# A change to a kernel

A Trainium2 kernel in Tile for eight cores. Each change is traced through the code before it is run; then its result is given, and at the end why.

## The inputs

From the reference program:

~~~python
kernel_name = 'mk_conv_preact_d2_conv_nhwc64_f3f681'
_drawn_inputs = setup_float32
def setup_float32(seed: int = 0):
    np.random.seed(seed)
    _w = jnp.asarray
    def _rec_inputs():
        import jax
        import jax.numpy as jnp
        _gk = jax.random.key(0)
        x = -0.000125 + 0.9999 * jax.random.normal(jax.random.fold_in(_gk, 1), (8, 256, 256, 64), jnp.float32)
        return x
    x = _rec_inputs()
    def _L0_conv_setup():
        import jax, jax.numpy as jnp
        import numpy as np
        N, R, C_IN, C_OUT, MODES = (8, 256, 64, 64, 16)
        key = jax.random.key(0)
        k1, k2, k3, k4, k5 = jax.random.split(key, 5)
        std = 1.0 / (C_IN * C_OUT) * np.sqrt(2.0)
        return {'X': jax.random.normal(k1, (N, R, R, C_IN), dtype=jnp.float32), 'W_res': jax.random.normal(k2, (C_IN, C_OUT), dtype=jnp.float32) / np.sqrt(C_IN), 'b_res': jax.random.normal(k3, (C_OUT,), dtype=jnp.float32) * 0.01, 'fw0': jax.random.normal(k4, (C_IN, C_OUT, MODES, MODES, 2), dtype=jnp.float32) * std, 'fw1': jax.random.normal(k5, (C_IN, C_OUT, MODES, MODES, 2), dtype=jnp.float32) * std}
    _L0_conv_all = _L0_conv_setup()
    _L0_conv_in = {k: v for k, v in _L0_conv_all.items() if k in ('W_res', 'b_res', 'fw0', 'fw1', )}
    del _L0_conv_all
    def _L1_conv_setup():
        import jax, jax.numpy as jnp
        import numpy as np
        M0F, M0B, M1 = (16, 16, 17)
        key = jax.random.key(0)
        k1, k2, k3 = jax.random.split(key, 3)
        X = jax.random.normal(k1, (16, 128, 128, 64), dtype=jnp.float32)
        kernel_re = jax.random.uniform(k2, (32, 17, 64, 64), dtype=jnp.float32)
        kernel_im = jax.random.uniform(k3, (32, 17, 64, 64), dtype=jnp.float32)
        return {'X': X, 'kernel_re': kernel_re, 'kernel_im': kernel_im}
    _L1_conv_all = _L1_conv_setup()
    _L1_conv_in = {k: v for k, v in _L1_conv_all.items() if k in ('kernel_re', 'kernel_im', )}
    del _L1_conv_all
    return {
        "x": x,
        "L0_conv_W_res": _L0_conv_in["W_res"],
        "L0_conv_b_res": _L0_conv_in["b_res"],
        "L0_conv_fw0": _L0_conv_in["fw0"],
        "L0_conv_fw1": _L0_conv_in["fw1"],
        "L1_conv_kernel_re": _L1_conv_in["kernel_re"],
        "L1_conv_kernel_im": _L1_conv_in["kernel_im"],
    }
def setup_float32(seed=0):
    import zlib
    import numpy as np
    out = dict(_drawn_inputs(seed))
    spreads = {}
    factors = {'L0_conv_b_res': 8.0, 'L0_conv_fw0': 64.0, 'L0_conv_fw1': 64.0}
    for name, (base, spread) in spreads.items():
        noise = np.random.default_rng([zlib.crc32(name.encode()), seed]).standard_normal(out[name].shape)
        drawn = base * np.exp(spread * noise) if base else spread * noise
        out[name] = jnp.asarray(drawn.astype(out[name].dtype))
    for name, factor in factors.items():
        out[name] = (out[name] * factor).astype(out[name].dtype)
    return out
def setup_inputs():
    return {k: jnp.asarray(v).astype(jnp.bfloat16) for k, v in setup_float32(0).items()}
~~~

## The kernel

This version passes the check below.

~~~python
import numpy as np
import ml_dtypes
from concourse import mybir, bass
from concourse.libnrt import PhysicalAddress, get_dma_mask_from_physical, logical_to_physical_core_id
G8 = [list(range(8))]
BF = mybir.dt.bfloat16
F32 = mybir.dt.float32
I32 = mybir.dt.int32
NLAND = 3
ALU = mybir.AluOpType
ACT = mybir.ActivationFunctionType
TH = 2.0 * np.pi / 256.0
NK = 17
POS = [ky // 2 if ky % 2 == 0 else 9 + ky // 2 for ky in range(NK)]
N_TOT = 65536.0
def input_shard_spec():
    e = ("core_a", "core_b", "hbm")
    return {
        "x": ("core_a", ("core_b", "hbm"), None, None),
        "L0_conv_fw0": (None, None, e, None, None),
        "L0_conv_fw1": (None, None, e, None, None),
        "L1_conv_kernel_re": (e, None, None, None),
        "L1_conv_kernel_im": (e, None, None, None),
    }
def _consts():
    p = np.arange(128)
    wp = np.arange(128)
    ky = np.arange(NK)
    g = np.zeros((128, 2, 3, NK))
    for wh in range(2):
        ph = TH * np.outer(wh * 128 + wp, ky)
        g[:, wh, 0] = np.sin(ph)
        g[:, wh, 1] = np.cos(ph)
        g[:, wh, 2] = -np.sin(ph)
    g2 = np.zeros((128, 128))
    for k in range(NK):
        al = (1.0 if k == 0 else 2.0) / N_TOT
        g2[2 * POS[k]] = al * np.cos(TH * k * wp)
        g2[2 * POS[k] + 1] = -al * np.sin(TH * k * wp)
    eye = np.eye(64)
    z = np.zeros((64, 64))
    mI = np.eye(128)
    mT = np.block([[z, -eye], [eye, z]])
    mD = np.block([[eye, z], [z, -eye]])
    mS = np.block([[z, eye], [eye, z]])
    sh = np.concatenate([g.reshape(128, -1), g2, mI, mT.T, mD.T, mS.T], axis=1)
    cores = []
    fcores = []
    for r in range(8):
        q, grp = r % 4, r // 4
        h = p // 2
        wh = p % 2
        H = 64 * q + h
        f1 = np.zeros((128, 2, NK, 2))
        for k in range(NK):
            for w_ in range(2):
                m = (wh == w_)
                f1[m, w_, k, 0] = np.cos(TH * k * H[m])
                f1[m, w_, k, 1] = np.sin(TH * k * H[m])
        inv = []
        for layer in range(2):
            I1 = np.zeros((128, 128))
            for par in range(2):
                sg = np.where((wh == 1) & (par == 1), -1.0, 1.0)
                for d in range(8):
                    for s in range(4):
                        if layer == 0:
                            kx = [2 * d, 2 * d + 1, 2 * d - 16, 2 * d - 15][s]
                        else:
                            e = 4 * d + s
                            kx = e if e < 16 else e - 32
                        row = par * 64 + (d * 4 + s) * 2
                        I1[row] = sg * np.cos(TH * kx * H)
                        I1[row + 1] = -sg * np.sin(TH * kx * H)
            inv.append(I1)
        a1 = (mI.T, mT.T) if r < 4 else (mD.T, mS.T)
        cores.append(np.concatenate([f1.reshape(128, -1), inv[0], inv[1], a1[0], a1[1]], axis=1))
        f = np.zeros((128, 8))
        f[:, grp] = 1.0
        if r == 0:
            f[:64, 2:4] = -N_TOT
            f[64:, 4:6] = -N_TOT
            f[:, 6] = N_TOT
        fcores.append(f)
    pm = ((p[:, None] % 64) // 2 == (p[None, :] % 64) // 2) / 131072.0
    sgn = np.where(p % 2 == 1, -1.0, 1.0).reshape(128, 1)
    fsh = np.concatenate([pm, np.eye(128), sgn], axis=1)
    bf = ml_dtypes.bfloat16
    return (sh.astype(bf), np.concatenate(cores, 0).astype(bf),
            fsh.astype(np.float32), np.concatenate(fcores, 0).astype(np.float32))
def kernel(tc, ins, outs):
    nc = tc.nc
    x, out = ins["x"], outs[0]
    c_sh, c_co, c_fs, c_fc = _consts()
    d_sh = nc.inline_tensor(c_sh, name="c_sh")
    d_co = nc.inline_tensor(c_co, name="c_co")
    d_fs = nc.inline_tensor(c_fs, name="c_fs")
    d_fc = nc.inline_tensor(c_fc, name="c_fc")
    from contextlib import ExitStack
    with ExitStack() as es:
        sb = es.enter_context(tc.sbuf_pool(name="sb", bufs=1))
        xp = es.enter_context(tc.sbuf_pool(name="xp", bufs=3))
        X = [None] * 4
        sh = sb.tile([128, c_sh.shape[1]], BF, name="sh")
        co = sb.tile([128, c_co.shape[1]], BF, name="co")
        fs = sb.tile([128, c_fs.shape[1]], F32, name="fs")
        fc = sb.tile([128, c_fc.shape[1]], F32, name="fc")
        Gm = sh[:, 0:102].rearrange("p (a f) -> p a f", a=2)
        G2 = sh[0:34, 102:230]
        cI, cT, cD, cS = [sh[:, 230 + 128 * i:230 + 128 * (i + 1)] for i in range(4)]
        F1 = co[:, 0:68]
        I1 = [co[:, 68 + 128 * i:68 + 128 * (i + 1)] for i in range(2)]
        L1m = [co[:, 324 + 128 * i:324 + 128 * (i + 1)] for i in range(2)]
        Pm = fs[:, 0:128]
        idf = fs[:, 128:256]
        sgn = fs[0:34, 256:257]
        gmask = fc[:, 0:2]
        dcm = fc[:, 2:6].rearrange("p (t s) -> p t s", t=2)
        ident = cI
        zz = sb.tile([128, 512], BF, name="zz")
        nc.vector.memset(zz[:], 0.0)
        nc.scalar.dma_start(out=sh[:], in_=d_sh[:, :])
        X[0] = xp.tile([128, 128, 64], BF, name="X", tag="X")
        x0src = x[0].rearrange("h (a w) c -> (h a) w c", a=2)
        for i in range(4):
            nc.sync.dma_start(out=X[0][:, 32 * i:32 * i + 32, :], in_=x0src[:, 32 * i:32 * i + 32, :])
        pid_a = nc.scalar.partition_id()
        pid = nc.sync.partition_id()
        nc.scalar.dma_start(out=co[:], in_=d_co[bass.ds(pid_a * 128, 128), :])
        nc.scalar.dma_start(out=fs[:], in_=d_fs[:, :])
        nc.scalar.dma_start(out=fc[:], in_=d_fc[bass.ds(pid_a * 128, 128), :])
        Wp0 = sb.tile([128, 2, NK, 2, 64], BF, name="Wp0")
        KT = sb.tile([128, 2, NK, 2, 64], BF, name="KT")
        Wb = sb.tile([65, 128], BF, name="Wb")
        Wd = sb.tile([128, 2, 64], BF, name="Wd")
        dcr = sb.tile([65, 8], BF, name="dcr")
        Zr = sb.tile([34, 2, 8, 4, 2, 64], BF, name="Zr")
        wk = es.enter_context(tc.sbuf_pool(name="wk", bufs=1))
        wk2 = es.enter_context(tc.sbuf_pool(name="wk2", bufs=2))
        sm = es.enter_context(tc.psum_pool(name="sm", bufs=6))
        gpp = es.enter_context(tc.psum_pool(name="gpp", bufs=1))
        dmp = gpp.tile([128, 512], F32, name="dmp", tag="dmp")
        es.enter_context(tc.manual_schedule())
        NOSYNC = mybir.DependencyInfo(mybir.DependencyClass.Sync, mybir.DependencyReason.DATA)
        gate = {}
        def xload(u, dep=None, parts=range(4)):
            src = x[u].rearrange("h (a w) c -> (h a) w c", a=2)
            for i in parts:
                d = nc.sync.dma_start(out=X[u][:, 32 * i:32 * i + 32, :], in_=src[:, 32 * i:32 * i + 32, :])
                if dep is not None:
                    tc.add_manual_dep(d.ins, dep.ins.name, NOSYNC, reason="gate")
        def evac(i, o, a):
            if i % 2:
                nc.vector.tensor_copy(o, a)
            else:
                nc.scalar.copy(o, a)
        def fl(ap):
            return ap.rearrange("p a b -> p (a b)")
        wsb_es = ExitStack()
        wsb = wsb_es.enter_context(tc.sbuf_pool(name="wsb", bufs=1))
        wt = {}
        def wload():
            nc.sync.dma_start(out=Wb[0:64, 0:64], in_=ins["L0_conv_W_res"][:, :])
            nc.sync.dma_start(out=Wb[64:65, 0:64], in_=ins["L0_conv_b_res"].rearrange("(a c) -> a c", a=1))
            nc.sync.dma_start(out=Wd[0:64, 0, :], in_=ins["L0_conv_W_res"][:, :])
            nc.sync.dma_start(out=Wd[64:128, 1, :], in_=ins["L0_conv_W_res"][:, :])
            for a in range(2):
                Nt = wsb.tile([128, 4100], BF, name="Nt%d" % a)
                wt[a] = Nt
                src = ins["L0_conv_fw%d" % a].rearrange("i o j k r -> i (o j k r)")
                nc.sync.dma_start(out=Nt[0:64, 1:4097], in_=src)
                nc.sync.dma_start(out=Nt[64:128, 0:4096], in_=src)
            Kn = wsb.tile([128, 2 * NK, 2, 64], BF, name="Kn")
            wt["K"] = Kn
            for ri, nm in enumerate(("re", "im")):
                kv = ins["L1_conv_kernel_" + nm].rearrange("(a b) y i j -> b i a y j", a=2)
                for b in range(2):
                    for a in range(2):
                        nc.sync.dma_start(out=Kn[64 * b:64 * b + 64, a * NK:(a + 1) * NK, ri, :], in_=kv[b, :, a])
        def wrepack():
            nc.vector.memset(Wp0[:, :, 16], 0.0)
            nc.vector.memset(dcr[:], 0.0)
            nc.vector.tensor_copy(dcr[64:65, 0:2], fc[64:65, 6:7].to_broadcast([1, 2]))
            for a in range(2):
                v = wt[a][:, 1:4097].rearrange("p (o j k r) -> p o j k r", o=64, j=2, k=16)[:, :, :, :, 0]
                for j in range(2):
                    (nc.vector.tensor_copy if a else nc.scalar.copy)(Wp0[:, a, 0:16, j, :].rearrange("p k o -> p o k"), v[:, :, j, :])
        def wprep():
            yield ("wait", 20.0)
            KTv = KT[:].rearrange("p a k b i -> p (a k) (b i)")
            for n0 in range(0, 34, 8):
                nn = min(8, 34 - n0)
                pt = sm.tile([128, 8, 128], BF, name="pt", tag="sm")
                for n in range(nn):
                    nc.tensor.transpose(pt[:, n, :], wt["K"][:, n0 + n, :, :].rearrange("p r j -> p (r j)"), ident)
                evac(n0 // 8, KTv[:, n0:n0 + nn, :], pt[:, 0:nn, :])
                yield ("pe", 0.6)
            wsb_es.close()
            gate["land"] = es.enter_context(tc.sbuf_pool(name="lp", bufs=NLAND))
        def gram(u, gp, t):
            for j in range(8):
                i = 8 * t + j
                ch = fl(X[u][:, 2 * i:2 * i + 2, :])
                nc.tensor.matmul(gp[:], ch, ch, start=(i == 0), stop=(i == 63))
        def xtr(u, xT, t):
            pt = sm.tile([128, 8, 128], BF, name="xtp", tag="sm")
            for j in range(8):
                i = 8 * t + j
                nc.tensor.transpose(pt[:, j, :], fl(X[u][:, 2 * i:2 * i + 2, :]), ident)
            evac(t, xT[:, 8 * t:8 * t + 8, :], pt[:])
        def fwd(u, layer, gp):
            Xu = X[u]
            yield ("acq", "A")
            A = wk2.tile([128, 68, 64], BF, name="A", tag="A")
            st = wk2.tile([128, 2], F32, name="st", tag="st")
            for i, c0 in enumerate(range(0, 64, 7)):
                n = min(7, 64 - c0)
                ps = sm.tile([128, 7, 68], F32, name="fps", tag="sm")
                for o_ in range(n):
                    nc.tensor.matmul(ps[:, o_, :], Xu[:, :, c0 + o_], F1, start=True, stop=True)
                evac(i, A[:, :, c0:c0 + n], ps[:, 0:n, :].rearrange("p c j -> p j c"))
                if c0 == 0:
                    gj = wk.tile([128, 128], F32, name="gj", tag="gj")
                    nc.vector.scalar_tensor_tensor(gj[:], gp[:], 1.0, idf, ALU.mult, ALU.mult, accum_out=st[:, 1:2])
                yield ("pe", 0.068 * n)
            yield ("rel", "G")
            yield ("wait", 0.7)
            S1 = wk2.tile([128, 8, 104], F32, name="S1", tag="S1")
            S1v = S1[:, :, 0:102].bitcast(BF).rearrange("p d (j f) -> p d j f", j=4)
            for t in range(2):
                pp = sm.tile([128, 9, 51], F32, name="pp", tag="sm")
                for k in range(9):
                    for wh in range(2):
                        j = wh * 34 + 2 * (8 * t + k)
                        nc.tensor.matmul(pp[:, k, :], fl(A[:, j:j + 2, :]), Gm[:, wh, :], start=(wh == 0), stop=(wh == 1))
                cp = nc.scalar.copy if t else nc.vector.tensor_copy
                if t == 0:
                    nc.vector.tensor_copy(st[:, 0:1], pp[:, 0, 17:18])
                    nc.vector.tensor_copy(S1[:, :, 102:104], st[:].unsqueeze(1).to_broadcast([128, 8, 2]))
                if layer == 0:
                    d0, e0 = (4 * t, 4 - 4 * t)
                    cp(S1v[:, d0:d0 + 4, 0:2, :].rearrange("p d j f -> p d (j f)"), pp[:, 0:8, :].rearrange("p (d j) f -> p d (j f)", j=2))
                    cp(S1v[:, e0:e0 + 4, 2:4, :], pp[:, 8:0:-1, :].rearrange("p (d j) f -> p d j f", j=2))
                else:
                    d0, e0 = (2 * t, 6 - 2 * t)
                    cp(S1v[:, d0:d0 + 2, :, :].rearrange("p d j f -> p d (j f)"), pp[:, 0:8, :].rearrange("p (d j) f -> p d (j f)", j=4))
                    cp(S1v[:, e0:e0 + 2, :, :], pp[:, 8:0:-1, :].rearrange("p (d j) f -> p d j f", j=4))
                yield ("pe", 0.6)
            yield ("rel", "A")
            yield ("acq", "R")
            R = wk2.tile([128, 8, 104], F32, name="R", tag="R")
            with tc.collective(replica_groups=G8, shared_outs=[R[:]], sems=1) as cc:
                (recv,) = cc.sems
                inc = cc.remote_dma_broadcast_einops(R[:], S1[:], remote_sem=recv, rearrange="R p S f -> S p R f")
                w = cc.wait_inc(recv, inc, acquire=[R[:]])
            gate[("R", u, layer)] = (R, w)
        def rsqrt(y, v):
            bits = wk.tile([128, 2], I32, name="bits", tag="bits")
            t = wk.tile([128, 2], F32, name="nt", tag="nt")
            hv = wk.tile([128, 2], F32, name="hv", tag="hv")
            nc.vector.tensor_scalar(bits[:], v[:].bitcast(I32), 1, None, ALU.logical_shift_right)
            nc.vector.tensor_scalar(y[:].bitcast(I32), bits[:], -1, 0x5F3759DF, ALU.mult, ALU.add)
            nc.vector.tensor_scalar(hv[:], v[:], -0.5, None, ALU.mult)
            for _ in range(2):
                nc.vector.tensor_tensor(t[:], y[:], y[:], ALU.mult)
                nc.vector.tensor_tensor(t[:], t[:], hv[:], ALU.mult)
                nc.vector.scalar_tensor_tensor(y[:], t[:], 1.5, y[:], ALU.add, ALU.mult)
        def mix(u, layer):
            R, _ = gate[("R", u, layer)]
            stp = sm.tile([128, 8, 2], F32, name="stp", tag="sm")
            nc.tensor.matmul(stp[:], Pm, R[:, :, 102:104], start=True, stop=True)
            ms = wk.tile([128, 2, 2], F32, name="ms", tag="ms")
            v = wk.tile([128, 2], F32, name="v", tag="v")
            r_ = wk.tile([128, 2], F32, name="r_", tag="r_")
            ng = wk.tile([128, 2, 2], F32, name="ng", tag="ng")
            nc.vector.tensor_reduce(ms[:], stp[:].rearrange("p (s r) f -> p s f r", s=2), mybir.AxisListType.X, ALU.add)
            nc.vector.tensor_tensor(v[:], ms[:, :, 0], ms[:, :, 0], ALU.mult)
            nc.vector.tensor_tensor(v[:], ms[:, :, 1], v[:], ALU.subtract)
            nc.vector.tensor_scalar(v[:], v[:], 0.0, 1e-5, ALU.max, ALU.add)
            rsqrt(r_, v)
            nc.vector.tensor_tensor(ng[:], dcm, ms[:, :, 0].unsqueeze(1).to_broadcast([128, 2, 2]), ALU.mult)
            up = sm.tile([128, 2, 4, 34], F32, name="up", tag="sm")
            Rv = R[:, :, 0:102].bitcast(BF).rearrange("p (s r) (j f) -> p s r j f", s=2, j=4)
            if layer == 0:
                grp = [(slice(0, 2), cI, cT), (slice(2, 4), cD, cS)]
            else:
                grp = [(slice(0, 4), L1m[0], L1m[1])]
            for sl, m1, m2 in grp:
                n = 0
                for m, f0 in ((m1, 17), (m2, 0)):
                    for r in range(4):
                        nc.tensor.matmul(up[:, :, sl, :], m, Rv[:, :, r, sl, f0:f0 + 34], start=(n == 0), stop=(n == 7))
                        n += 1
            yield ("pe", 1.2)
            yield ("rel", "R")
            Ub = wk2.tile([128, 2, NK, 2, 2, 2], BF, name="Ub", tag="Ub")
            for s in range(2):
                for a in range(2):
                    o = Ub[:, a, :, :, :, s].rearrange("p k b t -> p b t k")
                    i_ = up[:, s, 2 * a:2 * a + 2, :].rearrange("p b (t k) -> p b t k", t=2)
                    if a:
                        nc.vector.tensor_scalar(o, i_, r_[:, s:s + 1], None, ALU.mult)
                    else:
                        nc.scalar.activation(o, i_, ACT.Copy, scale=r_[:, s:s + 1])
            dcv = wk.tile([128, 2, 2], F32, name="dcv", tag="dcv")
            udc = up[:, :, 0, :].rearrange("p s (t k) -> p t s k", t=2)[:, :, :, 0]
            rb = r_[:].unsqueeze(1).to_broadcast([128, 2, 2])
            nc.vector.tensor_tensor(dcv[:], udc, ng[:], ALU.add)
            nc.vector.tensor_tensor(Ub[:, 0, 0, 0, :, :], dcv[:], rb, ALU.mult)
            W2 = None
            if layer == 0:
                nc.vector.tensor_tensor(dcr[0:64, 0:4].rearrange("p (t s) -> p t s", t=2), ng[0:64], r_[0:64].unsqueeze(1).to_broadcast([64, 2, 2]), ALU.mult)
                ro = wk.tile([128, 2], F32, name="ro", tag="ro")
                ro1 = wk.tile([128, 1], F32, name="ro1", tag="ro1")
                nc.vector.scalar_tensor_tensor(ro[:], r_[:], 1.0, gmask, ALU.mult, ALU.mult, accum_out=ro1[:])
                W2 = wk2.tile([128, 2, 64], BF, name="W2", tag="W2")
                nc.vector.tensor_scalar(W2[:], Wd[:], ro1[:], None, ALU.mult)
                gate[("W2", u)] = W2
            yield ("wait", 1.5)
            zp = sm.tile([128, 2, NK, 2, 2, 2], F32, name="zp", tag="sm")
            for a, ky in [(a, ky) for a in (0, 1) for ky in range(NK) if a + ky > 0] + [(0, 0)]:
                if True:
                    wl = (KT if layer else Wp0)[:, a, ky, :, :].rearrange("p b o -> p (b o)")
                    dc = layer == 0 and a == 0 and ky == 0
                    rhs = Ub[:, a, ky, :, :, :].rearrange("p b t s -> p (b t s)")
                    zo = zp[:, a, POS[ky], :, :, :].rearrange("p b t s -> p (b t s)")
                    nc.tensor.matmul(zo, wl, rhs, start=True, stop=not dc)
                    if dc:
                        nc.tensor.matmul(zo, Wb[:], dcr[:], start=False, stop=True)
            yield ("pe", 1.2)
            Z = wk2.tile([128, 2, 2, 2, NK, 2], BF, name="Zs", tag="Zs")
            for b in range(2):
                pr = slice(64 * b, 64 * b + 64)
                zi = zp[pr, :, :, b, :, :].rearrange("p a k t s -> p s (a k) t")
                zo = Z[pr].rearrange("p s v a k t -> p s v (a k) t")
                for s in range(2):
                    evac(b, zo[:, s, 0, :, :], zi[:, s, :, :])
                evac(b, zo[:, :, 1, :, 0], zi[:, :, :, 1])
                evac(b, zo[:, :, 1, :, 1], zi[:, :, :, 0])
            yield ("wait", 1.0)
            zt = sm.tile([34, 2, 2, 2, 128], BF, name="zt", tag="sm")
            for s in range(2):
                for a in range(2):
                    for v_ in range(2):
                        nc.tensor.transpose(zt[:, v_, s, a, :], Z[:, s, v_, a, :, :].rearrange("p k t -> p (k t)"), ident)
            yield ("pe", 0.5)
            S2 = wk.tile([34, 2, 4, 4, 2, 64], BF, name="S2", tag="S2")
            zti = zt[:].rearrange("p v s a (b c) -> p v (s a b) c", b=2)
            nc.scalar.copy(S2[:, :, 0, :, 0, :], zti[:, 0])
            nc.vector.tensor_scalar(S2[:, :, 0, :, 1, :], zti[:, 1], sgn, None, ALU.mult)
            S2v = S2[:].rearrange("p s q j r c -> p s q (j r c)")
            for q_ in range(1, 4):
                for s_ in range(2):
                    (nc.scalar.copy if (q_, s_) in ((1, 0), (3, 1)) else nc.vector.tensor_copy)(S2v[:, s_, q_, :], S2v[:, s_, 0, :])
            S2v = S2v.rearrange("p s q f -> p (s q) f")
            yield ("acq", "Z")
            with tc.collective(replica_groups=G8, shared_outs=[Zr[:]], sems=1) as cc:
                (recv,) = cc.sems
                inc = 0
                for par, (p0, p1) in enumerate(((0, 18), (18, 34))):
                    inc += cc.remote_dma_broadcast_einops(
                        Zr[p0:p1, par].rearrange("p r j i c -> p r (j i c)"), S2v[p0:p1],
                        remote_sem=recv, rearrange="R p S f -> S p R f")
                gate[("Z", u, layer)] = cc.wait_inc(recv, inc, acquire=[Zr[:]])
            yield ("wait", 5.5)
        def inverse(u):
            yield ("acq", "B")
            B = wk.tile([128, 64, 128], BF, name="B", tag="B")
            lw = Zr[:].rearrange("p a r j i c -> p (a r j i) c")
            for t in range(16):
                ps = sm.tile([128, 4, 128], F32, name="ips", tag="sm")
                for j in range(4):
                    nc.tensor.matmul(ps[:, j, :], lw[:, :, 4 * t + j], G2, start=True, stop=True)
                evac(t, B[:, 4 * t:4 * t + 4, :], ps[:])
                yield ("pe", 0.3)
            yield ("rel", "Z")
            yield ("wait", 0.5)
            gate["B"] = B
        def unit(u):
            if u > 0:
                yield ("acq", "X")
                X[u] = xp.tile([128, 128, 64], BF, name="X", tag="X")
                if u == 1:
                    xload(u, None, range(2))
                key = ("R", 0, 0) if u == 1 else (("Z", 0, 0) if u == 2 else ("Z", 1, 0))
                while key not in gate:
                    yield ("poll", 0.5)
                dep = gate[key]
                xload(u, dep[1] if u == 1 else dep, range(2, 4) if u == 1 else range(4))
                yield ("wait", 6.0 if u == 1 else 10.0)
            else:
                yield ("wait", 3.4)
            yield ("acq", "G")
            gp = gpp.tile([128, 128], F32, name="gp", tag="gp")
            for t in range(8):
                gram(u, gp, t)
                yield ("pe", 0.6)
            yield from fwd(u, 0, gp)
            if u == 0:
                wrepack()
            t_e1 = now[0]
            yield ("acq", "T")
            xT = wk.tile([128, 64, 128], BF, name="xT", tag="xT")
            for t in range(8):
                xtr(u, xT, t)
                yield ("pe", 0.55)
            if now[0] < t_e1 + 4.5:
                yield ("wait", t_e1 + 4.5 - now[0])
            yield from mix(u, 0)
            yield from inverse(u)
            yield ("acq", "G")
            B = gate["B"]
            gp = gpp.tile([128, 128], F32, name="gp", tag="gp")
            W2 = fl(gate[("W2", u)][:])
            for c in range(16):
                ps = sm.tile([128, 512], F32, name="mps", tag="sm")
                nc.tensor.matmul(ps[:], I1[0], B[:, :, 8 * c:8 * c + 8].rearrange("p c w -> p w c"), start=True, stop=False)
                for j in range(4):
                    nc.tensor.matmul(ps[:, 128 * j:128 * j + 128], xT[:, 4 * c + j, :], W2, start=False, stop=(j == 3))
                tmp = wk2.tile([128, 512], BF, name="tmp", tag="tmp", bufs=4)
                nc.scalar.activation(tmp[:], ps[:], ACT.Silu)
                xs = fl(X[u][:, 8 * c:8 * c + 8, :])
                nc.vector.tensor_tensor(xs, xs, tmp[:], ALU.add)
                yield ("pe", 0.55)
                if c >= 5 and c % 2 == 1:
                    gram(u, gp, c // 2 - 2)
                    yield ("pe", 0.55)
            yield ("rel", "B")
            yield ("rel", "T")
            for t in (6, 7):
                gram(u, gp, t)
                yield ("pe", 0.6)
            yield from fwd(u, 1, gp)
            yield ("wait", 4.5)
            yield from mix(u, 1)
            yield from inverse(u)
            B = gate["B"]
            for c in range(16):
                xs = fl(X[u][:, 8 * c:8 * c + 8, :])
                ps = sm.tile([128, 512], F32, name="mps", tag="sm")
                pe_add = c % 2 == 1
                nc.tensor.matmul(ps[:], I1[1], B[:, :, 8 * c:8 * c + 8].rearrange("p c w -> p w c"), start=True, stop=not pe_add)
                if pe_add:
                    nc.tensor.matmul(ps[:], ident, xs, start=False, stop=True)
                    nc.scalar.copy(xs, ps[:])
                else:
                    nc.vector.tensor_tensor(xs, xs, ps[:], ALU.add)
                done[u] += 1
                yield ("pe", 0.4)
            yield ("rel", "B")
        done = [0] * 4
        def gather():
            for u in range(4):
                for ch in range(8):
                    while done[u] < 2 * ch + 2:
                        yield ("poll", 0.5)
                    gather_chunk(u, ch)
                    yield ("wait", 5.8)
                yield ("rel", "X")
        def gather_chunk(u, ch):
            lands = [gate["land"].tile([128, 7, 512], BF, name="land%d" % i, tag="land%d" % i) for i in range(2)]
            srcs = [fl(X[u][:, 16 * ch + 8 * i:16 * ch + 8 * i + 8, :]) for i in range(2)]
            with tc.collective(replica_groups=G8, shared_outs=[l[:] for l in lands], sems=2, stream="g", alternate_barrier_sems=True) as cc:
                for arm in tc.SwitchCoreId([mybir.EngineType.Pool], n=128):
                    rank = arm.logical % 8
                    base = arm.logical - rank
                    phys = lambda r: logical_to_physical_core_id(base + r, arm.node_id_4, trn_type="TRN2")
                    root = phys(0)
                    if rank == 0:
                        cc.wait_entry_barrier(synchronizes=[l[:] for l in lands])
                        tot = sum(bin(get_dma_mask_from_physical(phys(r), root)).count("1") for r in range(1, 8))
                        for i in range(2):
                            cc.wait_inc(cc.sems[i], tot, acquire=[lands[i][:]])
                    else:
                        pa = PhysicalAddress.from_phys(root, node_id=arm.node_id_4)
                        for i in range(2):
                            cc.remote_dma(lands[i][:, rank - 1, :], srcs[i], remote_sem=cc.sems[i], pid=pa.pnc, routing_id=pa.rid,
                                          dma_engine_mask=get_dma_mask_from_physical(arm.pa.phys, root))
            with tc.If(pid == 0):
                for i in range(2):
                    c0 = 1024 * ch + 512 * i
                    o0 = out[u].rearrange("(q h) (a w) c -> (h a) q (w c)", q=4, a=2)[:, :, c0:c0 + 512]
                    o1 = out[4 + u].rearrange("(q h) (a w) c -> (h a) q (w c)", q=4, a=2)[:, :, c0:c0 + 512]
                    nc.sync.dma_start(out=o0[:, 0, :], in_=srcs[i])
                    nc.sync.dma_start(out=o0[:, 1:4, :], in_=lands[i][:, 0:3, :])
                    nc.sync.dma_start(out=o1, in_=lands[i][:, 3:7, :])
        nc.gpsimd.memset(Zr[:], 0.0)
        nc.gpsimd.memset(Wb[:], 0.0)
        nc.gpsimd.memset(Wd[:], 0.0)
        wload()
        free = {"A": 2, "R": 2, "Z": 1, "B": 1, "T": 1, "G": 1, "X": 2}
        streams = [[gather(), 0.0, None], [unit(0), 0.0, None], [wprep(), 0.0, None]] + [[unit(u), 0.0, None] for u in (1, 2, 3)]
        t = 0.0
        now = [0.0]
        while streams:
            now[0] = t
            pick = None
            for s in streams:
                if s[2] is not None:
                    if free[s[2]] == 0:
                        continue
                if s[1] <= t + 1e-9:
                    pick = s
                    break
            if pick is None:
                nxt = min(s[1] for s in streams if (s[2] is None or free[s[2]] > 0))
                while t < min(nxt, 85.0) - 0.15:
                    nc.tensor.matmul(dmp[:], zz[:, 0:128], zz[:, 0:512], start=True, stop=True)
                    t += 0.25
                t = max(t, nxt)
                continue
            if pick[2] is not None:
                free[pick[2]] -= 1
                pick[2] = None
            try:
                k, a = next(pick[0])
            except StopIteration:
                streams.remove(pick)
                continue
            if k == "pe":
                t += a
            elif k in ("wait", "poll"):
                pick[1] = t + a
            elif k == "acq":
                pick[2] = a
            elif k == "rel":
                free[a] += 1
~~~

## The check

Each version is built for the chip and then run in the instruction-level simulator with its race detector on. The run must end, and the outputs must be finite and agree with the reference within bounds. A version can fail by a data race, a semaphore race, a deadlock, NaN or inf, wrong values, a read of memory that it has not written, or a refusal by the build. The simulator fills memory that was never written with NaN and refuses most reads of bytes that still belong to an earlier tile. Tile gives a tile its slot at its first write; tiles of one tag take their slots in the order in which the code first writes them, while other ready work may be reordered; a deadlock over slots is found when the kernel is built.

## Change 1, to the kernel above

~~~diff
--- before.py
+++ after.py
@@ -6,7 +6,7 @@
 BF = mybir.dt.bfloat16
 F32 = mybir.dt.float32
 I32 = mybir.dt.int32
-NLAND = 3
+NLAND = 6
 ALU = mybir.AluOpType
 ACT = mybir.ActivationFunctionType
 TH = 2.0 * np.pi / 256.0
@@ -138,8 +138,7 @@
         wk = es.enter_context(tc.sbuf_pool(name="wk", bufs=1))
         wk2 = es.enter_context(tc.sbuf_pool(name="wk2", bufs=2))
         sm = es.enter_context(tc.psum_pool(name="sm", bufs=6))
-        gpp = es.enter_context(tc.psum_pool(name="gpp", bufs=1))
-        dmp = gpp.tile([128, 512], F32, name="dmp", tag="dmp")
+        gpp = es.enter_context(tc.psum_pool(name="gpp", bufs=2))
         es.enter_context(tc.manual_schedule())
         NOSYNC = mybir.DependencyInfo(mybir.DependencyClass.Sync, mybir.DependencyReason.DATA)
         gate = {}
@@ -170,13 +169,15 @@
                 src = ins["L0_conv_fw%d" % a].rearrange("i o j k r -> i (o j k r)")
                 nc.sync.dma_start(out=Nt[0:64, 1:4097], in_=src)
                 nc.sync.dma_start(out=Nt[64:128, 0:4096], in_=src)
+        def kload(dep):
             Kn = wsb.tile([128, 2 * NK, 2, 64], BF, name="Kn")
             wt["K"] = Kn
             for ri, nm in enumerate(("re", "im")):
                 kv = ins["L1_conv_kernel_" + nm].rearrange("(a b) y i j -> b i a y j", a=2)
                 for b in range(2):
                     for a in range(2):
-                        nc.sync.dma_start(out=Kn[64 * b:64 * b + 64, a * NK:(a + 1) * NK, ri, :], in_=kv[b, :, a])
+                        d = nc.sync.dma_start(out=Kn[64 * b:64 * b + 64, a * NK:(a + 1) * NK, ri, :], in_=kv[b, :, a])
+                        tc.add_manual_dep(d.ins, dep.ins.name, NOSYNC, reason="gate")
         def wrepack():
             nc.vector.memset(Wp0[:, :, 16], 0.0)
             nc.vector.memset(dcr[:], 0.0)
@@ -186,9 +187,13 @@
                 for j in range(2):
                     (nc.vector.tensor_copy if a else nc.scalar.copy)(Wp0[:, a, 0:16, j, :].rearrange("p k o -> p o k"), v[:, :, j, :])
         def wprep():
-            yield ("wait", 20.0)
+            while "K" not in wt:
+                yield ("poll", 0.5)
+            yield ("wait", 14.0)
             KTv = KT[:].rearrange("p a k b i -> p (a k) (b i)")
             for n0 in range(0, 34, 8):
+                yield ("acq", "V")
+                yield ("rel", "V")
                 nn = min(8, 34 - n0)
                 pt = sm.tile([128, 8, 128], BF, name="pt", tag="sm")
                 for n in range(nn):
@@ -197,6 +202,10 @@
                 yield ("pe", 0.6)
             wsb_es.close()
             gate["land"] = es.enter_context(tc.sbuf_pool(name="lp", bufs=NLAND))
+        def need(u):
+            if u:
+                yield ("acq", "V")
+                yield ("rel", "V")
         def gram(u, gp, t):
             for j in range(8):
                 i = 8 * t + j
@@ -215,6 +224,7 @@
             st = wk2.tile([128, 2], F32, name="st", tag="st")
             for i, c0 in enumerate(range(0, 64, 7)):
                 n = min(7, 64 - c0)
+                yield from need(u)
                 ps = sm.tile([128, 7, 68], F32, name="fps", tag="sm")
                 for o_ in range(n):
                     nc.tensor.matmul(ps[:, o_, :], Xu[:, :, c0 + o_], F1, start=True, stop=True)
@@ -258,14 +268,16 @@
             bits = wk.tile([128, 2], I32, name="bits", tag="bits")
             t = wk.tile([128, 2], F32, name="nt", tag="nt")
             hv = wk.tile([128, 2], F32, name="hv", tag="hv")
-            nc.vector.tensor_scalar(bits[:], v[:].bitcast(I32), 1, None, ALU.logical_shift_right)
+            nc.vector.tensor_scalar(bits[:], v[:].bitcast(I32), 0x7FFFFFFF, 1, ALU.bitwise_and, ALU.logical_shift_right)
             nc.vector.tensor_scalar(y[:].bitcast(I32), bits[:], -1, 0x5F3759DF, ALU.mult, ALU.add)
-            nc.vector.tensor_scalar(hv[:], v[:], -0.5, None, ALU.mult)
+            nc.vector.tensor_scalar(hv[:], v[:], 0.5, None, ALU.mult)
             for _ in range(2):
                 nc.vector.tensor_tensor(t[:], y[:], y[:], ALU.mult)
                 nc.vector.tensor_tensor(t[:], t[:], hv[:], ALU.mult)
                 nc.vector.scalar_tensor_tensor(y[:], t[:], 1.5, y[:], ALU.add, ALU.mult)
         def mix(u, layer):
+            if u == 0:
+                yield ("acq", "V")
             R, _ = gate[("R", u, layer)]
             stp = sm.tile([128, 8, 2], F32, name="stp", tag="sm")
             nc.tensor.matmul(stp[:], Pm, R[:, :, 102:104], start=True, stop=True)
@@ -274,9 +286,9 @@
             r_ = wk.tile([128, 2], F32, name="r_", tag="r_")
             ng = wk.tile([128, 2, 2], F32, name="ng", tag="ng")
             nc.vector.tensor_reduce(ms[:], stp[:].rearrange("p (s r) f -> p s f r", s=2), mybir.AxisListType.X, ALU.add)
-            nc.vector.tensor_tensor(v[:], ms[:, :, 0], ms[:, :, 0], ALU.mult)
-            nc.vector.tensor_tensor(v[:], ms[:, :, 1], v[:], ALU.subtract)
-            nc.vector.tensor_scalar(v[:], v[:], 0.0, 1e-5, ALU.max, ALU.add)
+            for s_ in range(2):
+                nc.vector.scalar_tensor_tensor(v[:, s_:s_ + 1], ms[:, s_, 0:1], ms[:, s_, 0:1], ms[:, s_, 1:2], ALU.mult, ALU.subtract)
+            nc.vector.tensor_scalar(v[:], v[:], 0.0, 1e-5, ALU.min, ALU.subtract)
             rsqrt(r_, v)
             nc.vector.tensor_tensor(ng[:], dcm, ms[:, :, 0].unsqueeze(1).to_broadcast([128, 2, 2]), ALU.mult)
             up = sm.tile([128, 2, 4, 34], F32, name="up", tag="sm")
@@ -362,12 +374,15 @@
                         Zr[p0:p1, par].rearrange("p r j i c -> p r (j i c)"), S2v[p0:p1],
                         remote_sem=recv, rearrange="R p S f -> S p R f")
                 gate[("Z", u, layer)] = cc.wait_inc(recv, inc, acquire=[Zr[:]])
+            if u == 0:
+                yield ("rel", "V")
             yield ("wait", 5.5)
         def inverse(u):
             yield ("acq", "B")
             B = wk.tile([128, 64, 128], BF, name="B", tag="B")
             lw = Zr[:].rearrange("p a r j i c -> p (a r j i) c")
             for t in range(16):
+                yield from need(u)
                 ps = sm.tile([128, 4, 128], F32, name="ips", tag="sm")
                 for j in range(4):
                     nc.tensor.matmul(ps[:, j, :], lw[:, :, 4 * t + j], G2, start=True, stop=True)
@@ -380,14 +395,14 @@
             if u > 0:
                 yield ("acq", "X")
                 X[u] = xp.tile([128, 128, 64], BF, name="X", tag="X")
-                if u == 1:
-                    xload(u, None, range(2))
                 key = ("R", 0, 0) if u == 1 else (("Z", 0, 0) if u == 2 else ("Z", 1, 0))
                 while key not in gate:
                     yield ("poll", 0.5)
                 dep = gate[key]
-                xload(u, dep[1] if u == 1 else dep, range(2, 4) if u == 1 else range(4))
-                yield ("wait", 6.0 if u == 1 else 10.0)
+                xload(u, dep[1] if u == 1 else dep)
+                if u == 1:
+                    kload(dep[1])
+                yield ("wait", 7.5 if u == 1 else 10.0)
             else:
                 yield ("wait", 3.4)
             yield ("acq", "G")
@@ -402,6 +417,7 @@
             yield ("acq", "T")
             xT = wk.tile([128, 64, 128], BF, name="xT", tag="xT")
             for t in range(8):
+                yield from need(u)
                 xtr(u, xT, t)
                 yield ("pe", 0.55)
             if now[0] < t_e1 + 4.5:
@@ -413,6 +429,7 @@
             gp = gpp.tile([128, 128], F32, name="gp", tag="gp")
             W2 = fl(gate[("W2", u)][:])
             for c in range(16):
+                yield from need(u)
                 ps = sm.tile([128, 512], F32, name="mps", tag="sm")
                 nc.tensor.matmul(ps[:], I1[0], B[:, :, 8 * c:8 * c + 8].rearrange("p c w -> p w c"), start=True, stop=False)
                 for j in range(4):
@@ -451,44 +468,42 @@
         done = [0] * 4
         def gather():
             for u in range(4):
-                for ch in range(8):
-                    while done[u] < 2 * ch + 2:
-                        yield ("poll", 0.5)
+                for ch in range(16):
+                    while done[u] < ch + 1:
+                        yield ("poll", 0.3)
                     gather_chunk(u, ch)
-                    yield ("wait", 5.8)
+                    yield ("wait", 2.8)
                 yield ("rel", "X")
         def gather_chunk(u, ch):
-            lands = [gate["land"].tile([128, 7, 512], BF, name="land%d" % i, tag="land%d" % i) for i in range(2)]
-            srcs = [fl(X[u][:, 16 * ch + 8 * i:16 * ch + 8 * i + 8, :]) for i in range(2)]
-            with tc.collective(replica_groups=G8, shared_outs=[l[:] for l in lands], sems=2, stream="g", alternate_barrier_sems=True) as cc:
+            land = gate["land"].tile([128, 7, 512], BF, name="land", tag="land")
+            src = fl(X[u][:, 8 * ch:8 * ch + 8, :])
+            with tc.collective(replica_groups=G8, shared_outs=[land[:]], sems=1, stream="g%d" % (ch % 2), alternate_barrier_sems=True) as cc:
+                (recv,) = cc.sems
                 for arm in tc.SwitchCoreId([mybir.EngineType.Pool], n=128):
                     rank = arm.logical % 8
                     base = arm.logical - rank
                     phys = lambda r: logical_to_physical_core_id(base + r, arm.node_id_4, trn_type="TRN2")
                     root = phys(0)
                     if rank == 0:
-                        cc.wait_entry_barrier(synchronizes=[l[:] for l in lands])
+                        cc.wait_entry_barrier(synchronizes=[land[:]])
                         tot = sum(bin(get_dma_mask_from_physical(phys(r), root)).count("1") for r in range(1, 8))
-                        for i in range(2):
-                            cc.wait_inc(cc.sems[i], tot, acquire=[lands[i][:]])
+                        cc.wait_inc(recv, tot, acquire=[land[:]])
                     else:
                         pa = PhysicalAddress.from_phys(root, node_id=arm.node_id_4)
-                        for i in range(2):
-                            cc.remote_dma(lands[i][:, rank - 1, :], srcs[i], remote_sem=cc.sems[i], pid=pa.pnc, routing_id=pa.rid,
-                                          dma_engine_mask=get_dma_mask_from_physical(arm.pa.phys, root))
+                        cc.remote_dma(land[:, rank - 1, :], src, remote_sem=recv, pid=pa.pnc, routing_id=pa.rid,
+                                      dma_engine_mask=get_dma_mask_from_physical(arm.pa.phys, root))
+            c0 = 512 * ch
+            o0 = out[u].rearrange("(q h) (a w) c -> (h a) q (w c)", q=4, a=2)[:, :, c0:c0 + 512]
+            o1 = out[4 + u].rearrange("(q h) (a w) c -> (h a) q (w c)", q=4, a=2)[:, :, c0:c0 + 512]
             with tc.If(pid == 0):
-                for i in range(2):
-                    c0 = 1024 * ch + 512 * i
-                    o0 = out[u].rearrange("(q h) (a w) c -> (h a) q (w c)", q=4, a=2)[:, :, c0:c0 + 512]
-                    o1 = out[4 + u].rearrange("(q h) (a w) c -> (h a) q (w c)", q=4, a=2)[:, :, c0:c0 + 512]
-                    nc.sync.dma_start(out=o0[:, 0, :], in_=srcs[i])
-                    nc.sync.dma_start(out=o0[:, 1:4, :], in_=lands[i][:, 0:3, :])
-                    nc.sync.dma_start(out=o1, in_=lands[i][:, 3:7, :])
+                nc.sync.dma_start(out=o0[:, 0, :], in_=src)
+                nc.sync.dma_start(out=o0[:, 1:4, :], in_=land[:, 0:3, :])
+                nc.sync.dma_start(out=o1, in_=land[:, 3:7, :])
         nc.gpsimd.memset(Zr[:], 0.0)
         nc.gpsimd.memset(Wb[:], 0.0)
         nc.gpsimd.memset(Wd[:], 0.0)
         wload()
-        free = {"A": 2, "R": 2, "Z": 1, "B": 1, "T": 1, "G": 1, "X": 2}
+        free = {"A": 2, "R": 2, "Z": 1, "B": 1, "T": 1, "G": 2, "X": 2, "V": 1}
         streams = [[gather(), 0.0, None], [unit(0), 0.0, None], [wprep(), 0.0, None]] + [[unit(u), 0.0, None] for u in (1, 2, 3)]
         t = 0.0
         now = [0.0]
@@ -504,6 +519,8 @@
                     break
             if pick is None:
                 nxt = min(s[1] for s in streams if (s[2] is None or free[s[2]] > 0))
+                if t < min(nxt, 85.0) - 0.15:
+                    dmp = sm.tile([128, 512], F32, name="dmp", tag="sm")
                 while t < min(nxt, 85.0) - 0.15:
                     nc.tensor.matmul(dmp[:], zz[:, 0:128], zz[:, 0:512], start=True, stop=True)
                     t += 0.25
~~~

### Trace

1. The diff in order.
- `NLAND` 3→6, used as `bufs` of pool `lp`.
- `gpp` gets `bufs=2` and the fixed `dmp` tile goes.
- `wload` loses `Kn`, which `kload(dep)` now loads behind a manual dependency.
- `wprep` polls for `"K"`, waits 14.0, and passes token `V` per chunk.
- `need(u)` takes and returns `V`. It is called in `fwd`, `inverse`, the `xT` loop and the layer-0 output loop.
- `rsqrt` and the variance work on the negated variance.
- `mix` of unit 0 holds `V` from its start to after the Z collective.
- Unit 1 loads all of X behind R(0,0), then calls `kload`.
- `gather` moves 16 chunks of one `land` tile on streams `g0`/`g1`.
- `free["G"]` becomes 2 and `V` 1. `dmp` becomes a tile of tag `sm`.

2. PSUM. Before: 6 `sm` + `dmp` + `gp` = 8 banks. After: 6 `sm` + 2 `gp` = 8. `dmp` is [128,512] F32, 2 KiB, one bank. It is only written, with `start=True`, and has no reader, so its slot frees after its own matmuls. Tiles held over a yield are `up`, `zp` and `zt` for tag `sm`, at most one per unit. `dmp` is not extended after another stream runs, because its `while` contains no yield.

3. `gp` with two slots. Unit 0's layer-1 gram can interleave with unit 1's gram. Would one `start=True` clear the other's sum? The Trainium skill's PSUM page says `first_mm` clears only its own 2 KiB bank; the two `gp` tiles lie in different banks. `G` = 2 matches `bufs=2`, and `rel G` follows the `gj` read of `gp`.

4. SBUF. Before, 2 tags × 3 × 7168 = 43008 B. After, 1 × 6 × 7168 = 43008 B. The sum is unchanged. `lp` still opens after `wsb_es.close()`.

5. `Kn` and close. Is `Nt` still read after the close? `wrepack` is emitted in the same generator step that sets `gate[("R",0,0)]`. `wt["K"]` appears only once unit 1 sees that gate, so `wrepack` precedes `kload` and hence the close. `Kn` is written whole: b in 0..1, a in 0..1, ri in 0..1 cover 128 partitions × 34 × 2 × 64. The transposes read it as a tracked tile.

6. Is `KT` written before `mix(0,1)` reads it, and does `gate["land"]` exist? Host clock: gram ends 8.2, the `fps` groups 12.55, wait 0.7, pp 1.2 → 14.45. Unit 0 then runs 8 `xtr` without a wait to 18.85. There unit 1 sees the gate and emits loads. `wprep` sees `K` near 20.15 and is due at 34.15. Unit 0's mix runs 18.95–24.35 and releases `V`. Inverse runs about 29.9–34.7; `wprep` gets one chunk; the output loop runs to about 47.4; grams and fps to 53.0. In the 0.7 wait `wprep` does two chunks (54.2). After pp (55.4) the 4.5 wait holds the last two, 56.6, then the close. `mix(0,1)` starts at 59.9. `KT` and `lp` are in time; the first `done[0]` increment comes later still.

7. `V` against `Z`. Unit 0 holds `V` while it asks for `Z`. A unit u>0 holds `Z` in `inverse`, where `yield from need(u)` asks for `V`. If unit 1 took `Z` before unit 0's `mix(0,1)` took it, the host loop would poll for ever. Can it? For `mix(0,0)` nobody else is near `Z`. For `mix(0,1)`: unit 1 needs `T`, free only at 47.4, and before that must finish gram and fwd. Unit 1 started gram at 26.35 and got about 6 of 8 before unit 0 resumed. From 47.4 to 56.6 unit 0 and `wprep` stand before it in the list. So at 59.9 unit 1 is inside `fwd(1,0)`, where `need` blocks it until `V` is returned. Unit 0 takes `Z` near 65 unopposed. After that unit 0 never takes `V` again, and `need` takes and returns it with no wait between. The cycle exists on paper and the order of the streams closes it.

8. Other tokens. R: two units may hold R while waiting for `T`. `T` is released before `fwd(u,1)` asks for R, so the next unit proceeds to `rel R`. `G` holders need `A`, whose holders release it before `acq R`. No cycle.

9. Sign change. `scalar_tensor_tensor(v, ms0, ms0, ms1, mult, subtract)` gives mean² − E2 = −var. `min 0`, `subtract 1e-5` gives −(var+eps). `hv` = 0.5·v = −0.5(var+eps), as before. Bits: sign masked, then shifted by 1, equal to the former bits. The two bitwise ops are of one class. Would 0x7FFFFFFF be rounded as fp32? The skill's scalar-operand page says an immediate in bit-vector mode is a raw 32-bit pattern. The pointer scalar `ms[:, s_, 0:1]` is [128,1] fp32 in SBUF. Both `v` columns are written before they are read.

10. Loads. X[1]'s four parts wait on R(0,0); its slot of `xp` is new, and the gram reads the tracked tile. On SP these block only later loads and stores; R(0,0) depends on X[0] and `co`, issued earlier. `kload` sits behind them, with no path back from R(0,0) to `Kn`.

11. Gather. Chunk ch reads columns 8ch..8ch+7 after `done[u] >= ch+1`; `done` rises after the write to `xs`. ch = 0, 7, 15 give c0 = 0, 3584, 7680; 7680+512 = 8192 = 128·64. Land index rank−1 is 0..6: rows 0:3 go to q 1..3, 3:7 to the second batch half, as before. Core 0 awaits `tot` on its one `recv`. `rel X` follows 16 chunks.

12. Streams. Chunks 0,2,4 use `g0`, 1,3,5 `g1`, each alternating barrier semaphores, so the spacing for reuse of one barrier semaphore grows from 2 chunks to 4. All cores emit the same order, and rank 0's Pool waits on each chunk in turn. How the builder assigns `recv` semaphores to streams is not printed; nothing shown makes the increments of two chunks meet one wait.

13. Weighing. No certain fault was found. The riskiest place is `V` held across `acq Z`, closed by the stream order and `need(u)` in `fwd`. The riskiest new access is `land` on two streams; the `acquire` orders core 0's own stores from it behind the arrivals. A semaphore race there or a host-side hang is the residual danger. A pass is expected.

Verdict before the run: it passes the check (chance of passing: 75 in 100).

### Result

The version deadlocked.

~~~text
concourse.bass_interp.DeadlockException: Deadlock detected!
Tile r__5008 (needed by I-5018, InstTensorScalarPtr from kernel.py::272) is waiting for a slot of tag 'r_' (without tag= or offset=, a tile's tag is its name) of pool 'wk' (bufs=1); all of that tag's slots are held by r__4968.
If the tiles on a line above must be live at the same time, raise bufs= for their tag or give some of them another tag.
Core 0, ins I-5019, InstTensorScalarPtr from kernel.py::273 deadlocked waiting for instruction I-5018, InstTensorScalarPtr from kernel.py::272 to start in instruction I-5019
Core 0, ins I-5020, InstTensorTensor from kernel.py::275 deadlocked waiting for instruction I-5018, InstTensorScalarPtr from kernel.py::272 to complete in instruction I-5020
Core 0, ins I-5020, InstTensorTensor from kernel.py::275 deadlocked waiting for instruction I-5019, InstTensorScalarPtr from kernel.py::273 to start in instruction I-5020
Core 0, ins I-5021, InstTensorTensor from kernel.py::276 deadlocked waiting for instruction I-5019, InstTensorScalarPtr from kernel.py::273 to complete in instruction I-5021
Core 0, ins I-5021, InstTensorTensor from kernel.py::276 deadlocked waiting for instruction I-5020, InstTensorTensor from kernel.py::275 to complete in instruction I-5021
Core 0, ins I-5022, InstTensorScalarPtr from kernel.py::277 deadlocked waiting for instruction I-5018, InstTensorScalarPtr from kernel.py::272 to complete in instruction I-5022
Core 0, ins I-5022, InstTensorScalarPtr from kernel.py::277 deadlocked waiting for instruction I-5020, InstTensorTensor from kernel.py::275 to complete in instruction I-5022
Core 0, ins I-5022, InstTensorScalarPtr from kernel.py::277 deadlocked waiting for instruction I-5021, InstTensorTensor from kernel.py::276 to complete in instruction I-5022
Core 0, ins I-5023, InstTensorTensor from kernel.py::275 deadlocked waiting for instruction I-5021, InstTensorTensor from kernel.py::276 to complete in instruction I-5023
[cut]
~~~

## Why change 1 failed

Another version passed the same check. Against the failing version (the hunks that bear on the fault; 5 others are left out):

~~~diff
--- before.py
+++ after.py
@@ -137,6 +137,7 @@
         Zr = sb.tile([34, 2, 8, 4, 2, 64], BF, name="Zr")
         wk = es.enter_context(tc.sbuf_pool(name="wk", bufs=1))
         wk2 = es.enter_context(tc.sbuf_pool(name="wk2", bufs=2))
+        wk3 = es.enter_context(tc.sbuf_pool(name="wk3", bufs=3))
         sm = es.enter_context(tc.psum_pool(name="sm", bufs=6))
         gpp = es.enter_context(tc.psum_pool(name="gpp", bufs=2))
         es.enter_context(tc.manual_schedule())
@@ -281,10 +282,10 @@
             R, _ = gate[("R", u, layer)]
             stp = sm.tile([128, 8, 2], F32, name="stp", tag="sm")
             nc.tensor.matmul(stp[:], Pm, R[:, :, 102:104], start=True, stop=True)
-            ms = wk.tile([128, 2, 2], F32, name="ms", tag="ms")
-            v = wk.tile([128, 2], F32, name="v", tag="v")
-            r_ = wk.tile([128, 2], F32, name="r_", tag="r_")
-            ng = wk.tile([128, 2, 2], F32, name="ng", tag="ng")
+            ms = wk3.tile([128, 2, 2], F32, name="ms", tag="ms")
+            v = wk3.tile([128, 2], F32, name="v", tag="v")
+            r_ = wk3.tile([128, 2], F32, name="r_", tag="r_")
+            ng = wk3.tile([128, 2, 2], F32, name="ng", tag="ng")
             nc.vector.tensor_reduce(ms[:], stp[:].rearrange("p (s r) f -> p s f r", s=2), mybir.AxisListType.X, ALU.add)
             for s_ in range(2):
                 nc.vector.scalar_tensor_tensor(v[:, s_:s_ + 1], ms[:, s_, 0:1], ms[:, s_, 0:1], ms[:, s_, 1:2], ALU.mult, ALU.subtract)
~~~

`r_` sits in pool `wk` with `bufs=1`. `mix` writes it in `rsqrt`, then runs `yield ("pe", 1.2)` and `yield ("rel", "R")`; only afterwards come its last readers, the `Ub` scaling, `rb` and, in layer 0, `dcr` and `ro`. At such a yield the host loop takes the first ready stream, so a unit earlier in the list can start its own `mix`.

The ids show that order. After r__4968 come `ng`, four Vector instructions, three `rsqrt` tiles, nine `rsqrt` instructions, the `ng` product and `up`, at 4987. Sixteen matmuls, the layer-0 count, end at 5003. Next come `stp`, its matmul, `ms`, `v` and r__5008, with nothing between. As `T` is 1, the second `mix` is likely a lower unit's layer 1; the message names no unit.

I-5018, the first write of r__5008, thus precedes the last readers of r__4968 under `manual_schedule`. It needs the slot that those later readers must free. The rule comes from the message: one slot, still held.

In the repair, `wk3` with `bufs=3` and `r_` and `ng` drawn from it remove the wait. `ng` crosses the same yield. This cures it. In the first passing kernel `r_` also had one slot, and no printed token forbade the interleaving; as that kernel passed, its host order did not reach it.

On a chip. The build stops while the instructions are being ordered, so no program exists and nothing reaches a chip.

The trace in hindsight. No step visited the slots of the single-slot `wk` tiles of `mix`. Step 2 asked which tiles live over a yield, but for PSUM only: "Tiles held over a yield are `up`, `zp` and `zt`". In SBUF, `r_` and `ng` are held over `yield ("pe", 1.2)` too. Step 8 followed tokens alone and ended "No cycle". It assumed that tokens bound every slot, yet none covers `wk`'s `r_`, and its own `R` of 2 admits two units into `mix`.

The printed code showed the danger. A unit's layer-1 `mix` follows `yield ("wait", 4.5)`, and the next unit's eight `xtr` trips cost 4.4. If the next unit's own `t_e1 + 4.5` has passed by the end of those trips, its `mix` can begin within the last 1.2 of that wait; its `pe` of 1.2 then carries the clock to the end of the wait or past it, and the earlier unit is picked first. Step 7 traced this contest for `Z` and `V` only, and `V` is taken in `mix` only when `u == 0`.

Step 13's reserve, a semaphore race or a host-side hang, missed the slot wait.

To carry over. When a change to a hand-ordered, multi-stream kernel alters waits or token counts, list every SBUF and PSUM tile that lives across a yield. For each, check that its `bufs` or a token covers all the streams that can stand at that yield together.
